# A change to a kernel

A Trainium2 kernel in raw Bass for eight cores. Each change is traced through the code before it is run; then its result is given, and at the end why.

## The inputs

From the reference program:

~~~python
kernel_name = 'mk_flamingo_gated_d1_seqx_r4_c58f4e'
~~~

The reference program's inputs, by name, type and shape, before any split over the cores:

~~~text
x: float32 [4, 1024, 256]
ctx_1024: float32 [4, 77, 256]
mask_BxS2_ff1: float32 [4, 77]
g_xattn: float32 [1]
g_ffn: float32 [1]
L0_xattn_wq: float32 [256, 256]
L0_xattn_wk: float32 [256, 256]
L0_xattn_wv: float32 [256, 256]
L0_xattn_ln_gamma: float32 [256]
L0_xattn_ln_beta: float32 [256]
L0_xattn_dense_w: float32 [256, 256]
L0_xattn_dense_b: float32 [256]
L0_ffn_wqkv: float32 [2, 256, 1536]
L0_ffn_q_scale: float32 [2, 64]
L0_ffn_k_scale: float32 [2, 64]
L0_ffn_wo: float32 [2, 512, 256]
L0_ffn_ln_g: float32 [2, 256]
L0_ffn_ln_b: float32 [2, 256]
L0_ffn_w1: float32 [2, 256, 1364]
L0_ffn_b1: float32 [2, 1364]
L0_ffn_w2: float32 [2, 682, 256]
L0_ffn_b2: float32 [2, 256]
~~~

## The kernel

This version passes the check below. Parts that the changes do not touch are left out, as marked.

~~~python
from contextlib import ExitStack
import numpy as np
import concourse.bass as bass
from concourse import mybir
from concourse.alu_op_type import AluOpType as ALU
ACT = mybir.ActivationFunctionType
AX = mybir.AxisListType
F32 = mybir.dt.float32
BF16 = mybir.dt.bfloat16
F32R = mybir.dt.float32r
P = 128
D = 256
DC = D // P
NB, S = 4, 1024
CTX = 77
LAYERS = 2
EPS5, EPS6 = 1e-5, 1e-6
XH, XD = 16, 16
XHC = P // XD
KVC = P + XHC
ROWS_OF_HEAD = S * XD // D
QT = S // P
H, HD = 8, 64
INNER = H * HD
HP = H // 2
HID = 682
MC = 114
NM = -(-HID // MC)
MW = [MC] * (NM - 1) + [HID - MC * (NM - 1)]
AW = DC * 3 * INNER + HP * D
MASKED = -1e30
LN_SCALE = 2.0 ** 20
NCORES = 8
T = 6
OWN = T - 1
FIRST_OUT = OWN * P
SECOND_AT = S - T * P
XHN = T * P // ROWS_OF_HEAD
GROUPS = ((1, 2), (3, 4, 5))
GMAX = max(len(g) for g in GROUPS)
NG = len(GROUPS)
XG = QT // 2
# ... lines 43 to 48 stand in the diff
    t = np.maximum(np.arange(T * P) + first_token, 0).astype(np.float32)
    freqs = (t[:, None] * inv[None, :]).astype(np.float32)
    freqs = np.concatenate([freqs, freqs], -1)
    base = ((half + np.float32(0.4 * HD)) / np.float32(1.4 * HD)).astype(np.float32)
    power = ((t - S // 2) / np.float32(64.0)).astype(np.float32)
    scale = (base[None, :] ** power[:, None]).astype(np.float32)
    scale = np.concatenate([scale, scale], -1)
    cos, sin = np.cos(freqs), np.sin(freqs)
    sign = np.concatenate([np.ones(HD // 2), -np.ones(HD // 2)]).astype(np.float32)
    t4 = np.stack([np.stack([cos * scale, sin * scale * sign], 1),
                   np.stack([cos / scale, sin / scale * sign], 1)], 1).astype(np.float32)
# ... lines 60 to 68 stand in the diff
def block_diagonal():
    f = np.arange(P)[:, None] // XD
    c = np.concatenate([np.arange(P) // XD, np.arange(XHC)])[None, :]
    return np.repeat((f == c).astype(np.float32)[:, None, :], DC, 1)
ROW = {"gamma": 0, "beta": D, "dense_b": 2 * D, "gates": 3 * D}
ROW["b2"] = ROW["gates"] + 2
ROW["qk_scale"] = ROW["b2"] + LAYERS * D
ROW_W = ROW["qk_scale"] + LAYERS * 2 * HD
COL = {"q_gamma": 0, "q_beta": DC, "mask": 2 * DC, "halo": 2 * DC + 1, "ln": 2 * DC + 2}
COL["b1"] = COL["ln"] + LAYERS * 2 * DC
COL_W = COL["b1"] + LAYERS * 2 * NM
def program(nc, ctx_in, x_seq, x_own, xw_in, dw, rows_in, cols_in, kv_rows_in, wqkv, wo, w1, w2,
            tables_in, masks_in, blocks_in, ident_in, out):
    ctx = ExitStack()
    with ctx:
        place = {"": -(-nc.sbuf_base // 64) * 64}
        def sb(name, shape, dt=F32, over=None, skip=0):
            words = int(np.prod(shape[1:])) * (2 if dt == BF16 else 4) // 4
            place[name] = place[over] + 4 * skip if over else place[""]
            if not over:
                place[""] += -(-words * 4 // 32) * 32
            return nc.alloc_sbuf_tensor_at(name, shape, dt, offset=place[name])
        def sem(name):
            return ctx.enter_context(nc.semaphore(name))
        def sems(names):
            return [sem(n) for n in names.split()]
        state = sb("state", [P, T, D])
        x1 = sb("x1", [P, T, D])
        ident = sb("ident", [P, P])
        identb = sb("identb", [P, P], BF16)
        rows = sb("rows", [P, ROW_W])
        cols = sb("cols", [P, COL_W])
        tanh_g = sb("tanh_g", [P, 2])
        attn_hi_sb = sb("attn_hi_sb", [P, AW], F32R)
        attn_lo_sb = sb("attn_lo_sb", [P, AW], F32R)
        attn_w = sb("attn_w", [P, AW], over="attn_lo_sb")
        w1_hi, w1_lo = (sb(n, [P, DC * 2 * HID], F32R) for n in ("w1_hi", "w1_lo"))
        w1_flat = sb("w1_flat", [P, DC * 2 * HID], over="w1_lo")
        w2_s = [sb(n, [MC, NM, D], F32R) for n in ("w2_hi", "w2_lo")]
        w2_in = sb("w2_in", [MC, NM, D], over="w2_lo")
        def attn_views(w):
            return (w[:, 0:DC * 3 * INNER].rearrange("p (c n) -> p c n", c=DC),
                    w[:, DC * 3 * INNER:AW].rearrange("p (c n) -> p c n", c=HP))
        def w1_view(w):
            return w[:, :].rearrange("p (c n) -> p c n", c=DC)
        wqkv_in, wo_in = attn_views(attn_w)
# ... lines 115 to 127 stand in the diff
        rn = sb("rn", [P, 2, 2 * H])
        khat = sb("khat", [P, INNER])
        rot = sb("rot", [P, 2, 2, INNER])
        qS = sb("qS", [P, 2, HP, P], F32R)
        negmax = sb("negmax", [P, 2, H])
        rowmax = sb("rowmax", [P, 2, H])
        lsum = sb("lsum", [P, 2, H])
        linv = sb("linv", [P, H])
        onorm = sb("onorm", [P, INNER])
        oT = sb("oT", [P, 2, HP, P], F32R)
        NMAX = GMAX * P
        shifted = sb("shifted", [P, T, P])
        fst = sb("fst", [P, GMAX, 2, 6])
        fmv = sb("fmv", [P, GMAX, 2])
        fve = sb("fve", [P, GMAX])
        frs = sb("frs", [P, GMAX])
        hn = sb("hn", [P, GMAX, D])
        hnT = sb("hnT", [P, DC, NMAX], over="rot")
        hnTh = sb("hnTh", [P, DC, NMAX], F32R, over="rot", skip=DC * NMAX)
        hnTl = sb("hnTl", [P, DC, NMAX], F32R, over="sq")
        hid = sb("hid", [P, NM, NMAX], over="values", skip=INNER)
        hidl = sb("hidl", [P, NM, NMAX], F32R, over="hid")
        hidh = sb("hidh", [P, NM, NMAX], F32R, over="probs")
        gel = sb("gel", [P, 2, NMAX], over="probs", skip=NM * NMAX)
        minus_half = sb("minus_half", [P, 8])
        half_log = sb("half_log", [P, 1])
        ones = sb("ones", [P, P])
        ps = [ctx.enter_context(nc.psum_tensor(f"ps{i}", [P, 512], F32)) for i in range(8)]
        xw = sb("xw", [P, DC, 3 * D], over="kH", skip=3840)
        dw_sb = sb("dw_sb", [P, DC, D], over="kH", skip=5376)
        kv_rows = sb("kv_rows", [CTX, 2, D], over="kL", skip=QT * D)
        gT = sb("gT", [P, D], over="sq")
        bT = sb("bT", [P, D], over="sq", skip=D)
        blocks = sb("blocks", [P, DC, KVC], over="kL", skip=QT * D + 2 * D)
# ... lines 162 to 166 left out
        xq = sb("xq", [P, QT, D], over="kL")
# ... lines 168 to 171 left out
        qTs = sb("qTs", [P, DC, QT, P], over="values")
        att = sb("att", [P, XHN, QT, XD], over="pT")
        attT = sb("attT", [P, DC, XHN, ROWS_OF_HEAD], over="kH")
        kvh = sb("kvh", [CTX, 2, D], over="kH", skip=2048)
        kp = sb("kp", [CTX, D], over="kH", skip=2560)
        vp = sb("vp", [CTX, DC, KVC], over="kH", skip=2816)
        ctx_sb = sb("ctx_sb", [CTX, D], over="kH", skip=3328)
        ctxT = sb("ctxT", [P, DC, P], over="kH", skip=3584)
        zinv = sb("zinv", [P, QT, XHN], over="khat")
        NORM_TILES = {"lnx": (XG, 2), "lnq": (XG, 2), "lno": (YG, NYG), "lnf": (YG, NYG)}
        st_of, mv_of, ve_of, rs_of, nm_of = (
            {(t, k): sb(f"{t}{k}_{w}", [P, *((n,) + shape)]) for t, (n, groups) in NORM_TILES.items() for k in range(groups)}
            for w, shape in (("st", (6,)), ("mv", (2,)), ("ve", ()), ("rs", ()), ("nm", ())))
        assert place[""] <= nc.sbuf_top, place[""]
        d_ctx, d_xw, d_rows, d_cols, d_own, d_dense, d_blocks, d_small, d_attn_w, d_output_w, d_tab, d_ffn_w, d_out = sems(
            "d_ctx d_xw d_rows d_cols d_own d_dense d_blocks d_small d_attn_w d_output_w d_tab d_ffn_w d_out")
        d_xq = sems("d_xq0 d_xq1")
        d_shifted = [sem(f"d_shifted{t}") for t in range(T)]
        consts_set, half_log_set, vp_ones, column_zeroed, tanh_done, folded, tab_ready = sems(
            "consts_set half_log_set vp_ones column_zeroed tanh_done folded tab_ready")
        attn_hi, attn_lo, attn_lo_pool, w1_rounded, w1_split, w2_rounded, w2_split = sems(
            "attn_hi attn_lo attn_lo_pool w1_rounded w1_split w2_rounded w2_split")
        ctxT_ps, ctxT_ready, ctx_projected, ctx_stats, ctx_moments, ctx_var, ctx_rstd, ctx_normed, ctx_features = sems(
            "ctxT_ps ctxT_ready ctx_projected ctx_stats ctx_moments ctx_var ctx_rstd ctx_normed ctx_features")
        key_values_ps, key_values_ready = sems("key_values_ps key_values_ready")
        st_done, mv_done, ve_done, rs_done, std_inverted, normed = (
            {t: sem(f"{t}_{w}") for t in NORM_TILES}
            for w in ("stats", "moments", "var", "rstd", "std_inverted", "normed"))
        beta_added, xT_ps, xT_ready, queries_ps, xqT_ps, relu_ready, qprime_ready, attended = sems(
# ... lines 201 to 207 stand in the diff
            "k_squared k_summed k_clipped k_logged k_guessed k_newton")
        q_squared, q_summed, q_clipped, q_logged, q_guessed, q_newton = sems(
            "q_squared q_summed q_clipped q_logged q_guessed q_newton")
        q_prod, khat_ready, k_prod, qT_ps, kT_ps, q_hi, q_lo, k_hi, k_lo = sems(
            "q_prod khat_ready k_prod qT_ps kT_ps q_hi q_lo k_hi k_lo")
        scored, maxed, bias_ready, exped, pT_ps, pTA_ready, pTB_ready, pv_done = sems(
            "scored maxed bias_ready exped pT_ps pTA_ready pTB_ready pv_done")
        linv_ready, on_ready, oT_ps, oT_ready, oTlo_ready, wo_done, x_attn = sems(
            "linv_ready on_ready oT_ps oT_ready oTlo_ready wo_done x_attn")
        ffn_stats, ffn_moments, ffn_var, ffn_rstd, hn_ready, hnT_ps, hnT_ready, hnT_hi, hnT_lo0, hnT_lo1 = sems(
            "ffn_stats ffn_moments ffn_var ffn_rstd hn_ready hnT_ps hnT_ready hnT_hi hnT_lo0 hnT_lo1")
        expanded, gelu_ready, hid_ready, hid_hi, hid_lo, contracted, b2_added, summed_out = sems(
            "expanded gelu_ready hid_ready hid_hi hid_lo contracted b2_added summed_out")
        block = ctx.enter_context(nc.Block())
        HALF_SPLIT = ((0, 0), (0, 1), (1, 0))
        def f32(ap):
            return ap.bitcast(F32)
        def attn_parts():
            return [tuple(w[:, :, i * INNER:(i + 1) * INNER] for w in (wqkv_in, *wqkv_s)) for i in range(3)]\
                + [(wo_in, *wo_s)]
        def kv_before(l, t):
            return t if l == 0 else T + t - 1
        def q_before(l, t):
            return l * OWN + t - 1
        def first_tile(l):
            return 0 if l == 0 else 1
        def row(name, width, at=0, parts=P):
            return rows[0:parts, ROW[name] + at:ROW[name] + at + width]
        def col(name, at=0, width=1, parts=P):
            return cols[0:parts, COL[name] + at:COL[name] + at + width]
        def inputs_ready(l, t):
            return t + 1 if l == 0 else T + OWN * (l - 1) + t
        def k_bank(t):
            return ps[5] if t else ps[0]
        def kT_bank(t):
            return ps[5] if t else ps[2]
        def v_bank(t):
            return ps[6] if t else ps[1]
        def xT_bank(k, i):
            return ps[(0, 6)[k] + i]
        def queries_bank(k, i):
            return ps[(2, 6)[k] + i]
        def xqT_bank(k, i):
            return ps[(0, 2)[k] + i]
        def y_bank(t):
            return ps[(0, 1, 2, 3, 7, 4)[t]][:, 0:D]
        def group_width(g):
            return len(GROUPS[g]) * P
        def hnT_bank(g, c):
            return ps[6][:, c * group_width(g):(c + 1) * group_width(g)] if g == 0 else ps[5 - c][:, 0:group_width(g)]
        def hidden_bank(g, m, part):
            if g == 0:
                return ps[(5, 4, 0, 1, 2, 3)[m]][:, part * group_width(g):(part + 1) * group_width(g)]
            return ps[2 * (m % 2) + part][:, 0:group_width(g)]
        def output_bank(t):
# ... lines 263 to 268 stand in the diff
            sp.dma_start(xq[:, 0:XG, :], x_view[:, 0:XG, :]).then_inc(d_xq[0], 16)
            sp.dma_start(ident[:, :], ident_in).then_inc(d_ctx, 16)
            sp.dma_start(ctx_sb[:, :], ctx_in).then_inc(d_ctx, 16)
            sp.dma_start(xw[:, :, :], xw_in).then_inc(d_xw, 16)
            sp.dma_start(xq[:, XG:QT, :], x_view[:, XG:QT, :]).then_inc(d_xq[1], 16)
            sp.dma_start(cols[:, :], cols_in).then_inc(d_cols, 16)
            sp.dma_start(kv_rows[:, :, :], kv_rows_in.partition_broadcast(CTX)).then_inc(d_rows, 16)
            sp.dma_start(rows[:, :], rows_in.partition_broadcast(P)).then_inc(d_rows, 16)
            sp.dma_start(blocks[:, :, :], blocks_in).then_inc(d_blocks, 16)
            sp.dma_start(dw_sb[:, :, :], dw.rearrange("(c p) n -> p c n", p=P)).then_inc(d_dense, 16)
            sp.dma_start(state[:, :, :], x_own.rearrange("(w p) d -> p w d", p=P)).then_inc(d_own, 16)
            def load_qkv_weights(l):
                sp.dma_start(wqkv_in, wqkv[l].rearrange("(c p) n -> p c n", p=P)).then_inc(d_attn_w, 16)
            def load_output_weights(l):
                sp.dma_start(wo_in, wo[l].rearrange("(c p) n -> p c n", p=P)).then_inc(d_output_w, 16)
            def load_ffn_weights(l):
                sp.dma_start(w1_in, w1[l].rearrange("(c p) n -> p c n", p=P)).then_inc(d_ffn_w, 16)
                sp.dma_start(w2_in[0:MC, 0:NM - 1, :], w2[l][0:MC * (NM - 1), :].rearrange("(m p) n -> p m n", p=MC))\
                  .then_inc(d_ffn_w, 16)
                sp.dma_start(w2_in[0:MW[-1], NM - 1, :], w2[l][MC * (NM - 1):HID, :]).then_inc(d_ffn_w, 16)
            def load_shifted(l, t):
                half = slice(P, D)
                sp.wait_ge(x_attn, q_before(l, t) + 1)
                if l:
                    sp.wait_ge(hn_ready, q_before(l - 1, t) + 1)
                sp.dma_start(shifted[1:P - 1, t, :], state[0:P - 2, t, half]).then_inc(d_shifted[t], 16)
# ... lines 295 to 313 left out
                sp.dma_start(out_view[:, t - 1, :], x1[:, t, :]).then_inc(d_out, 16)
            sp.wait_ge(d_out, 16 * OWN)
        @block.gpsimd
        def _(pool):
            pool.dma_start(mask_sb[:, :, :, :], masks_in).then_inc(d_small, 16)
            pool.dma_start(identb[:, :], ident_in).then_inc(d_small, 16)
            pool.memset(f32(xT[:, 0, 1, 0:1]), 0.0)
            pool.memset(f32(xT[:, 1, 1, 0:1]), 0.0).then_inc(column_zeroed, 1)
            pool.memset(minus_half[:, :], -0.5).then_inc(consts_set, 1)
            pool.wait_ge(consts_set, 1)
            def inverse_std(t, k, done):
                pool.wait_ge(ve_done[t], k + 1)
                pool.tensor_tensor(rs_of[t, k][:, :], ve_of[t, k][:, :], minus_half[:, 0:NORM_TILES[t][0]], ALU.pow)\
                    .then_inc(done, 1)
            def rstd_and_shift(t, k):
                inverse_std(t, k, std_inverted[t])
                pool.wait_ge(std_inverted[t], k + 1)
                pool.tensor_tensor(nm_of[t, k][:, :], nm_of[t, k][:, :], rs_of[t, k][:, :], ALU.mult)\
                    .then_inc(rs_done[t], 1)
            rstd_and_shift("lnx", 0)
            rstd_and_shift("lnx", 1)
            rstd_and_shift("lnq", 0)
            pool.wait_ge(ctx_var, 1)
            pool.tensor_tensor(crs[:, :], cve[:, :], minus_half[0:CTX, 0:2], ALU.pow).then_inc(ctx_rstd, 1)
            rstd_and_shift("lnq", 1)
            pool.wait_ge(folded, 1)
# ... lines 340 to 345 stand in the diff
                    pool.wait_ge(attn_hi, 4 * l + i + 1)
                    pool.tensor_tensor(lo, loaded, f32(hi), ALU.subtract).then_inc(attn_lo_pool, 1)
            split_attn(0, (2, 1, 0))
            inverse_std("lno", 0, rs_done["lno"])
            inverse_std("lno", 1, rs_done["lno"])
            rstd_and_shift("lnf", 0)
            inverse_std("lno", 2, rs_done["lno"])
            rstd_and_shift("lnf", 1)
            rstd_and_shift("lnf", 2)
            def rotate_keys(l, t):
                n = kv_before(l, t)
                pool.wait_ge(khat_ready, n + 1)
                pool.wait_ge(kT_ps, n)
                src = khat[:, :].rearrange("p (h d) -> p h d", h=H)
                pool.tensor_tensor(rot[:, 1, 0, :].rearrange("p (h d) -> p h d", h=H), src,
                                   tab[:, l, t:t + 1, 1, 0, :].to_broadcast((P, H, HD)), ALU.mult)
                dst = rot[:, 1, 1, :].rearrange("p (h a e) -> p h a e", h=H, a=2)
                src = khat[:, :].rearrange("p (h a e) -> p h a e", h=H, a=2)
                for a in range(2):
                    ins = pool.tensor_tensor(
                        dst[:, :, 1 - a, :], src[:, :, a, :],
                        tab[:, l, t:t + 1, 1, 1, a * 32:a * 32 + 32].to_broadcast((P, H, 32)), ALU.mult)
                ins.then_inc(k_prod, 1)
            def split_w1(l, piece, pieces):
                width = DC * 2 * HID // pieces
                part = slice(piece * width, (piece + 1) * width)
# ... lines 372 to 375 left out
                pool.tensor_tensor(w1_lo[:, part], w1_flat[:, part], f32(w1_hi[:, part]), ALU.subtract)\
                    .then_inc(w1_split, 1)
            def split_w2(l):
                parts = ((slice(0, MC), slice(0, NM - 1)), (slice(0, MW[-1]), slice(NM - 1, NM)))
# ... lines 380 to 384 left out
                for i, (r, m) in enumerate(parts):
                    pool.wait_ge(w2_rounded, 2 * l + i + 1)
                    pool.tensor_tensor(w2_s[1][r, m, :], w2_in[r, m, :], f32(w2_s[0][r, m, :]),
                                       ALU.subtract).then_inc(w2_split, 1)
# ... lines 389 to 392 left out
            def split_hnT(l, g):
                pool.wait_ge(hnT_hi, (l * NG + g) * DC + 1)
                pool.tensor_tensor(hnTl[:, 0, 0:group_width(g)], hnT[:, 0, 0:group_width(g)],
                                   f32(hnTh[:, 0, 0:group_width(g)]), ALU.subtract).then_inc(hnT_lo0, 1)
# ... lines 397 to 402 left out
            def split_hid(l, g):
                width = len(GROUPS[g]) * P
                for m in range(NM):
                    pool.wait_ge(hid_hi, (l * NG + g) * NM + m + 1)
                    pool.tensor_tensor(hidl[0:MW[m], m, 0:width], hid[0:MW[m], m, 0:width],
                                       f32(hidh[0:MW[m], m, 0:width]), ALU.subtract).then_inc(hid_lo, 1)
            split_attn(0, (3,))
            pool.wait_ge(ones_set, 1)
# ... lines 411 to 436 left out
        def _(act):
# ... lines 438 to 483 left out
            def inner_input(k):
                for j in range(YG):
# ... lines 486 to 489 left out
                    if t == 0:
                        ins.then_inc(halo_normed, 1)
                        act.wait_ge(halo_normed, 1)
# ... lines 493 to 505 left out
                act.wait_ge(q_summed, n)
                act.wait_ge(q_prod, n + 1)
                act.activation(sq[:, 1, :], ps[4][:, :], ACT.Square).then_inc(q_squared, 1)
            def guess_rsqrt(l, n, half, clipped, logged, guessed):
                c = slice(half * H, half * H + H)
                act.wait_ge(clipped, n + 1)
                act.activation(lns[:, c], ssum[:, c], ACT.Ln, scale=LN_SCALE).then_inc(logged, 1)
                act.wait_ge(logged, n + 1)
                act.activation(y0[:, c], lns[:, c], ACT.Exp, scale=-0.5, bias=half_log[:, 0:1]).then_inc(guessed, 1)
            def guess_k(l, t):
                guess_rsqrt(l, kv_before(l, t), 0, k_clipped, k_logged, k_guessed)
            def guess_q(l, t):
                guess_rsqrt(l, q_before(l, t), 1, q_clipped, q_logged, q_guessed)
            def copy_v(l, t):
                act.wait_ge(v_proj, kv_before(l, t) + 1)
                act.activation(values[:, value_slot(l, t), :], v_bank(t)[:, :], ACT.Copy).then_inc(v_ready, 1)
            def round_q(l, t):
                n = q_before(l, t)
                for i in range(2):
                    own = slice(HD * i, HD * i + HD)
                    act.wait_ge(qT_ps, n + 1)
                    act.activation(qS[own, i, :, :], ps[4][own, :].rearrange("p (h t) -> p h t", h=HP), ACT.Copy)\
                       .then_inc(q_hi, 1)
            def round_k(l, t):
                n = kv_before(l, t)
                for i in range(2):
# ... lines 532 to 538 stand in the diff
                act.wait_ge(pT_ps, 2 * n)
                for i in range(4):
                    h = 4 * a + 2 * (i % 2) + i // 2
                    act.wait_ge(bias_ready, 4 * n + 2 * a + i // 2 + 1)
                    act.activation(probs[:, a, i, :], ps[2 * a + i // 2][:, (i % 2) * D:(i % 2 + 1) * D], ACT.Exp,
                                   scale=rn[:, t % 2, H + h:H + h + 1], bias=negmax[:, t % 2, h:h + 1],
                                   accum_out=lsum[:, t % 2, h:h + 1]).then_inc(exped, 1)
            def copy_pT(l, t, a):
                n = q_before(l, t)
                act.wait_ge(pT_ps, 2 * n + a + 1)
                act.wait_ge(pv_done, 2 * n)
                for i in range(2):
                    ins = act.activation(pT[:, a, 2 * i:2 * i + 2, :, :],
                                         ps[2 * a + i][:, :].rearrange("p (h b q) -> p h b q", h=2, b=2), ACT.Copy)
                ins.then_inc((pTA_ready, pTB_ready)[a], 1)
            def step(l, t):
                exps(l, t, 0)
                square_k(l, t + 1)
                exps(l, t, 1)
                guess_k(l, t + 1)
                copy_pT(l, t, 0)
                copy_pT(l, t, 1)
                square_q(l, t + 1)
                guess_q(l, t + 1)
                if t + 2 < T:
                    copy_hT(l, t + 2)
# ... lines 565 to 629 left out
        def _(pe):
# ... lines 631 to 687 left out
                        mm.then_inc(attT_ps, 1)
            def dense():
                heads = P // ROWS_OF_HEAD
                for t in range(T):
                    pe.wait_ge(d_dense, 16)
                    pe.wait_ge(d_rows, 32)
                    pe.wait_ge(attT_ready, t // 2 + 1)
                    for c in range(DC):
                        mm = pe.matmul(y_bank(t),
                                       attT[:, c, t * heads:(t + 1) * heads, :].rearrange("p h a -> p (h a)"),
                                       dw_sb[:, c, :], start=(c == 0), stop=False)
                    pe.wait_ge(ones_set, 1)
                    mm = pe.matmul(y_bank(t), ones[0:1, :], row("dense_b", D, parts=1), start=False, stop=True)
                    mm.then_inc(dense_done, 1)
            transposes_x(0)
            queries(0)
            transposes_x(1)
            project_context()
            queries(1)
            transposes_q(0)
            transposes_q(1)
            key_values()
            pe.wait_ge(key_values_ready, 1)
            attend(0)
            attend(1)
# ... lines 713 to 718 stand in the diff
                    pe.wait_ge(after, count)
                for c in range(DC):
                    mm = pe.transpose(ps[6][:, c * P:(c + 1) * P], state[:, t, c * P:(c + 1) * P], ident[:, :])
                mm.then_inc(hT_ps, 1)
            def project(l, t, i, bank, done):
                pe.wait_ge(hTlo_ready, kv_before(l, t) + 1)
                for c in range(DC):
                    at = t * P + 1 - c
                    for n, (a, b) in enumerate(HALF_SPLIT):
                        mm = pe.matmul(bank[:, :], xT[:, a, c, at:at + P], wqkv_s[b][:, c, i * INNER:(i + 1) * INNER],
                                       start=(c == n == 0), stop=(c == DC - 1 and n == 2))
                mm.then_inc(done, 1)
            def project_q(l, t):
                project(l, t, 0, ps[4], q_proj)
            def project_k(l, t):
                project(l, t, 1, k_bank(t), k_proj)
            def project_v(l, t):
                project(l, t, 2, v_bank(t), v_proj)
            def transpose_rotated(l, i, bank, done):
                for hp in range(HP):
                    for a in range(2):
                        mm = pe.matmul(bank[:, hp * P:(hp + 1) * P], rot[:, i, a, hp * P:(hp + 1) * P],
                                       ident[:, :], start=(a == 0), stop=(a == 1), is_transpose=True)
                mm.then_inc(done, 1)
            def transpose_q(l, t):
                pe.wait_ge(q_prod, q_before(l, t) + 1)
                pe.wait_ge(q_squared, q_before(l, t) + 1)
                transpose_rotated(l, 0, ps[4], qT_ps)
            def transpose_k(l, t):
                pe.wait_ge(k_prod, kv_before(l, t) + 1)
                transpose_rotated(l, 1, kT_bank(t), kT_ps)
            def score(l, t, a):
# ... lines 751 to 759 stand in the diff
                        pe.wait_ge(q_lo, 2 * n + i + 1)
# ... lines 761 to 770 stand in the diff
                    pe.wait_ge(exped, 8 * q_before(l, t) + 4 * a + 2 * (i // 2) + 2)
                    for b in range(2):
                        c = (2 * (i % 2) + b) * P
                        mm = pe.transpose(ps[2 * a + i // 2][:, c:c + P], probs[:, a, i, b * P:(b + 1) * P], ident[:, :])
                mm.then_inc(pT_ps, 1)
            def weigh(l, t, a):
                n = q_before(l, t)
                pe.wait_ge((pTA_ready, pTB_ready)[a], n + 1)
                pe.wait_ge(oTlo_ready, n)
                if a == 0:
                    pe.wait_ge(v_ready, kv_before(l, t) + 1)
                for i in range(4):
# ... lines 783 to 789 stand in the diff
                for hp in range(HP):
                    mm = pe.transpose(ps[7][:, hp * P:(hp + 1) * P], onorm[:, hp * P:(hp + 1) * P], ident[:, :])
                mm.then_inc(oT_ps, 1)
            def project_out(l, t):
                pe.wait_ge(attn_lo_pool, 4 + 2 * l)
                pe.wait_ge(oTlo_ready, q_before(l, t) + 1)
                for hp in range(HP):
                    for n, (a, b) in enumerate(HALF_SPLIT):
                        mm = pe.matmul(ps[6][:, 0:D], oT[:, a, hp, :], wo_s[b][:, hp, :],
                                       start=(hp == n == 0), stop=(hp == HP - 1 and n == 2))
                mm.then_inc(wo_done, 1)
            def step(l, t):
                score(l, t, 0)
                score(l, t, 1)
                project_k(l, t + 1)
                project_q(l, t + 1)
                if t > 1:
                    transpose_o(l, t - 1)
                transpose_p(l, t, 0)
                transpose_p(l, t, 1)
                if t > 1:
                    pe.wait_ge(v_ready, kv_before(l, t + 1) + 1)
                    project_out(l, t - 1)
                weigh(l, t, 0)
                if t + 2 < T:
                    if t > 1:
# ... lines 816 to 831 left out
            def expand(l, g, m):
# ... lines 833 to 835 left out
                for part, off in ((0, HID), (1, 0)):
                    bank = hidden_bank(g, m, part)
                    for c in range(DC):
                        pe.wait_ge((hnT_lo0, hnT_lo1)[c], base + 1)
                        w = slice(off + m * MC, off + m * MC + MW[m])
                        for n, (i, j) in enumerate(HALF_SPLIT):
                            mm = pe.matmul(bank[0:MW[m]], w1_s[i][:, c, w], (hnTh, hnTl)[j][:, c, 0:group_width(g)],
# ... lines 843 to 922 left out
        def _(dve):
            dve.memset(half_log[:, :], 0.5 * float(np.log(LN_SCALE))).then_inc(half_log_set, 1)
            dve.memset(ones[:, :], 1.0).then_inc(ones_set, 1)
# ... lines 926 to 951 left out
            def context_features():
# ... lines 953 to 955 left out
                for i in range(2):
                    dve.tensor_scalar(kvh[:, i, :], ps[4][0:CTX, i * D:(i + 1) * D], cmv[:, i, 0:1], crs[:, i:i + 1],
                                      ALU.subtract, ALU.mult).then_inc(ctx_normed, 1)
# ... lines 959 to 967 left out
                em = col("mask", parts=CTX)
# ... lines 969 to 972 left out
            def mask_key_values():
                dve.wait_ge(key_values_ps, 1)
                dve.wait_ge(d_blocks, 16)
                dve.tensor_tensor(kvs[:, :, :], ps[5][:, 0:DC * KVC].rearrange("p (c n) -> p c n", c=DC),
                                  blocks[:, :, :], ALU.mult).then_inc(key_values_ready, 1)
# ... lines 978 to 982 left out
            def divide(s):
                def heads(j):
                    return ps[4 + j][:, 0:DC * KVC].rearrange("p (c n) -> p c n", c=DC)
                own = [min(XHC, XHN - c * XHC) for c in range(DC)]
                for j in range(XG):
                    n = XG * s + j
                    dve.wait_ge(attended, n + 1)
                    for c in range(DC):
                        ins = dve.tensor_scalar(zinv[:, n, c * XHC:c * XHC + own[c]], heads(j)[:, c, P:P + own[c]], EPS6, None,
# ... lines 992 to 996 left out
                    for c in range(DC):
                        ins = dve.tensor_tensor(
                            att[:, c * XHC:c * XHC + own[c], n, :],
                            heads(j)[:, c, 0:own[c] * XD].rearrange("p (h e) -> p h e", h=own[c]),
                            zinv[:, n, c * XHC:c * XHC + own[c]].unsqueeze(2).to_broadcast((P, own[c], XD)), ALU.mult)
# ... lines 1002 to 1005 left out
            def centre(k):
                for j in range(YG):
                    t = k * YG + j
                    dve.scalar_tensor_tensor(out=x1[:, t, :], in0=y_bank(t), scalar=mv_of["lno", k][:, j, 0:1], in1=gT[:, :],
                                             op0=ALU.subtract, op1=ALU.mult).then_inc(y_centred, 1)
# ... lines 1011 to 1020 left out
            def scale_tables(l):
                dve.wait_ge(d_tab, 16)
                for i in range(2):
                    scale = row("qk_scale", HD, (l * 2 + i) * HD).unsqueeze(1)
                    for a in range(2):
                        ins = dve.tensor_tensor(tab[:, l, :, i, a, :], tab[:, 0, :, i, a, :],
                                                scale.to_broadcast((P, T, HD)), ALU.mult)
# ... lines 1028 to 1044 left out
            def split_hT(l, t):
                n = kv_before(l, t)
                dve.wait_ge(hT_ready, n + 1)
                part = slice(1 + t * P, 1 + (t + 1) * P)
                dve.tensor_tensor(xT[:, 1, :, part], ps[6][:, 0:D].rearrange("p (c t) -> p c t", c=DC),
                                  f32(xT[:, 0, :, part]), ALU.subtract).then_inc(hTlo_ready, 1)
            def split_oT(l, t):
                n = q_before(l, t)
                dve.wait_ge(oT_ps, n + 1)
                dve.tensor_copy(oT[:, 0, :, :], ps[7][:, :].rearrange("p (h t) -> p h t", h=HP)).then_inc(oT_ready, 1)
                dve.wait_ge(oT_ready, n + 1)
                dve.tensor_tensor(oT[:, 1, :, :], ps[7][:, :].rearrange("p (h t) -> p h t", h=HP),
                                  f32(oT[:, 0, :, :]), ALU.subtract).then_inc(oTlo_ready, 1)
            def sum_squares(l, n, half, squared, summed, clipped):
                c = slice(half * H, half * H + H)
# ... lines 1060 to 1068 left out
            def rotate(l, t, i, src, done):
                dve.tensor_tensor(rot[:, i, 0, :].rearrange("p (h d) -> p h d", h=H), src.rearrange("p (h d) -> p h d", h=H),
                                  tab[:, l, t:t + 1, i, 0, :].to_broadcast((P, H, HD)), ALU.mult)
# ... lines 1072 to 1086 left out
            def refine_rsqrt(l, t, n, half, guessed, newton, steps):
                c = slice(half * H, half * H + H)
# ... lines 1089 to 1093 left out
                dve.wait_ge(newton, steps * n + 2)
                dve.scalar_tensor_tensor(out=rn[:, t % 2, c], in0=yb[:, c], scalar=1.5, in1=y0[:, c],
                                         op0=ALU.add, op1=ALU.mult).then_inc(newton, 1)
                if half:
                    dve.wait_ge(newton, steps * n + 3)
                    dve.tensor_scalar(rn[:, t % 2, c], rn[:, t % 2, c], 8.0, None, ALU.mult).then_inc(newton, 1)
            def refine_k(l, t):
                refine_rsqrt(l, t, kv_before(l, t), 0, k_guessed, k_newton, 3)
            def refine_q(l, t):
                refine_rsqrt(l, t, q_before(l, t), 1, q_guessed, q_newton, 4)
            def normalise_keys(l, t):
                n = kv_before(l, t)
                dve.wait_ge(k_newton, 3 * n + 3)
                dve.wait_ge(k_prod, n)
                dve.tensor_tensor(khat[:, :].rearrange("p (h d) -> p h d", h=H),
                                  k_bank(t)[:, :].rearrange("p (h d) -> p h d", h=H),
                                  rn[:, t % 2, 0:H].unsqueeze(2).to_broadcast((P, H, HD)), ALU.mult).then_inc(khat_ready, 1)
            def split_q(l, t):
                n = q_before(l, t)
                for i in range(2):
                    own, other = (slice(HD * j, HD * j + HD) for j in (i, 1 - i))
                    dve.wait_ge(q_hi, 2 * n + i + 1)
                    dve.tensor_tensor(qS[other, i, :, :], ps[4][own, :].rearrange("p (h t) -> p h t", h=HP),
                                      f32(qS[own, i, :, :]), ALU.subtract).then_inc(q_lo, 1)
            def split_k(l, t):
                n = kv_before(l, t)
# ... lines 1120 to 1127 stand in the diff
                    heads = slice(4 * a + i, 4 * a + i + 3, 2)
                    dve.wait_ge(scored, 4 * n + 2 * a + i + 1)
                    dve.tensor_reduce(rowmax[:, t % 2, heads], ps[2 * a + i][:, :].rearrange("p (j k) -> p j k", j=2),
                                      AX.X, ALU.max, negate=True).then_inc(maxed, 1)
                    dve.wait_ge(maxed, 4 * n + 2 * a + i + 1)
                    dve.wait_ge(q_newton, 4 * n + 4)
                    dve.tensor_tensor(negmax[:, t % 2, heads], rowmax[:, t % 2, heads],
                                      rn[:, t % 2, H + heads.start:H + heads.stop:2], ALU.mult).then_inc(bias_ready, 1)
            def add_to_state(l, t):
                dve.wait_ge(wo_done, q_before(l, t) + 1)
                dve.tensor_tensor(state[:, t, :], ps[6][:, 0:D], state[:, t, :], ALU.add).then_inc(x_attn, 1)
            def normalise_o(l, t):
                n = q_before(l, t)
                dve.wait_ge(exped, 8 * n + 8)
                dve.reciprocal(linv[:, :], lsum[:, t % 2, :]).then_inc(linv_ready, 1)
                dve.wait_ge(linv_ready, n + 1)
                dve.wait_ge(pv_done, 2 * n + 2)
                dve.tensor_tensor(onorm[:, :].rearrange("p (h d) -> p h d", h=H),
                                  ps[7][:, :].rearrange("p (h d) -> p h d", h=H),
                                  linv[:, :].unsqueeze(2).to_broadcast((P, H, HD)), ALU.mult).then_inc(on_ready, 1)
            def tile_stats(l, g, which):
                dve.wait_ge(ffn_rstd, l * NG + g)
                for j in which:
                    t = GROUPS[g][j]
                    dve.wait_ge(x_attn, q_before(l, t) + 1)
                    dve.bn_stats(fst[:, j, 0, :], state[:, t, 0:P]).then_inc(ffn_stats, 1)
                    dve.wait_ge(d_shifted[t], (l + 1) * 48)
                    dve.bn_stats(fst[:, j, 1, :], shifted[:, t, :]).then_inc(ffn_stats, 1)
            def group_var(l, g):
                n, before = len(GROUPS[g]), q_before(l, GROUPS[g][0])
                dve.wait_ge(ffn_stats, 2 * (before + n))
                for j in range(n):
                    dve.bn_aggr(fmv[:, j, :], fst[:, j, :, :]).then_inc(ffn_moments, 1)
                dve.wait_ge(ffn_moments, before + n)
                dve.tensor_scalar(fve[:, 0:n], fmv[:, 0:n, 1], EPS5, None, ALU.add).then_inc(ffn_var, 1)
            def group_apply(l, g):
# ... lines 1164 to 1166 left out
                for j, t in enumerate(GROUPS[g]):
                    dve.tensor_scalar(hn[:, j, 0:P], state[:, t, 0:P], fmv[:, j, 0:1], frs[:, j:j + 1],
                                      ALU.subtract, ALU.mult)
                    dve.tensor_scalar(hn[:, j, P:D], shifted[:, t, :], fmv[:, j, 0:1], frs[:, j:j + 1],
                                      ALU.subtract, ALU.mult).then_inc(hn_ready, 1)
# ... lines 1172 to 1195 left out
            def round_hnT(l, g):
# ... lines 1197 to 1201 left out
                dve.tensor_tensor(hnTl[:, 1, 0:width], hnT[:, 1, 0:width], f32(hnTh[:, 1, 0:width]), ALU.subtract)\
# ... lines 1203 to 1213 left out
            def add_output(l, t):
# ... lines 1215 to 1219 left out
                else:
                    dve.wait_ge(x1_gated, t)
# ... lines 1222 to 1224 left out
            def gate_state(l, t):
                dve.wait_ge(b2_added, q_before(l, t) + 1)
                dve.scalar_tensor_tensor(out=x1[:, t, :], in0=state[:, t, :], scalar=tanh_g[:, 1:2], in1=x1[:, t, :],
                                         op0=ALU.mult, op1=ALU.add).then_inc(x1_gated, 1)
            def split_attn(l, i):
                loaded, hi, lo = attn_parts()[i]
                dve.wait_ge(attn_hi, 4 * l + i + 1)
                dve.tensor_tensor(lo, loaded, f32(hi), ALU.subtract).then_inc(attn_lo, 1)
# ... lines 1233 to 1316 left out
def kernel(x, ctx_1024, mask_BxS2_ff1, g_xattn, g_ffn, L0_xattn_wq, L0_xattn_wk, L0_xattn_wv, L0_xattn_ln_gamma,
# ... lines 1318 to 1321 left out
    x, context, mask = np.asarray(x), np.asarray(ctx_1024), np.asarray(mask_BxS2_ff1)
# ... lines 1323 to 1326 left out
    def columns(v, width):
        n = -(-v.size // width)
        c = np.zeros((n * width,), np.float32)
        c[:v.size] = v
        return np.concatenate([c.reshape(n, width), np.zeros((n, P - width), np.float32)], 1).T
    ln_cols = [columns(np.asarray(v)[l], P) for l in range(LAYERS) for v in (L0_ffn_ln_g, L0_ffn_ln_b)]
    b1_cols = [columns(np.asarray(L0_ffn_b1)[l][a * HID:(a + 1) * HID], MC) for l in range(LAYERS) for a in range(2)]
    shared = {"dw": np.asarray(L0_xattn_dense_w), "rows": rows, "wqkv": np.asarray(L0_ffn_wqkv), "wo": np.asarray(L0_ffn_wo),
              "w1": np.asarray(L0_ffn_w1), "w2": np.asarray(L0_ffn_w2), "blocks": block_diagonal(),
              "ident": np.eye(P, dtype=np.float32)}
    in_maps = []
    for core in range(NCORES):
# ... lines 1339 to 1346 left out
        halo = np.full((P, 1), 1.0 if second else 0.0, np.float32)
        own = x[b, SECOND_AT:] if second else np.concatenate([np.zeros((P, D), np.float32), x[b, :OWN * P]])
        in_maps.append(shared | {
            "ctx": context[b], "x_seq": x[b], "x_own": own,
            "xw": xw.reshape(DC, P, 3 * D).transpose(1, 0, 2),
            "cols": np.concatenate([columns(gamma_h, P), columns(beta_h, P), columns(mask[b], CTX), halo, *ln_cols, *b1_cols], 1),
# ... lines 1353 to 1367 left out
~~~

## The check

Each version is built for the chip and then run in the instruction-level simulator with its race detector on. The run must end, and the outputs must be finite and agree with the reference within bounds. A version can fail by a data race, a semaphore race, a deadlock, NaN or inf, wrong values, a read of memory that it has not written, or a refusal by the build. The simulator fills memory that was never written with NaN and refuses most reads of bytes that still belong to an earlier tile.

## Change 1, to the kernel above

~~~diff
--- before.py
+++ after.py
@@ -43,6 +43,7 @@
 W1_PIECES = 4
 YG = 2
 NYG = T // YG
+KS = 3
 def position_tables(first_token):
     half = np.arange(0, HD, 2, dtype=np.float32)
     inv = (np.float32(1.0) / np.float32(10000.0) ** (half / np.float32(HD))).astype(np.float32)
@@ -60,9 +61,10 @@
     return np.ascontiguousarray(t4.reshape(T, P, 2, 2, HD).transpose(1, 0, 2, 3, 4))
 def masks(second):
     q, k = np.arange(P)[:, None], np.arange(P)[None, :]
-    m = np.zeros((P, 2, 2, P), np.float32)
+    m = np.zeros((P, 3, 2, P), np.float32)
     m[:, :, 0] = np.where(k < q, MASKED, 0.0)[:, None]
     m[:, :, 1] = np.where(k > q, MASKED, 0.0)[:, None]
+    m[:, 2] = m[:, 2, ::-1]
     if not second:
         m[:, 0, 0] = MASKED
     return m
@@ -115,13 +117,14 @@
         wqkv_s, wo_s = zip(attn_views(attn_hi_sb), attn_views(attn_lo_sb))
         w1_in, w1_s = w1_view(w1_flat), (w1_view(w1_hi), w1_view(w1_lo))
         tab = sb("tab", [P, LAYERS, T, 2, 2, HD])
-        mask_sb = sb("mask_sb", [P, 2, 2, P], BF16)
+        mask_sb = sb("mask_sb", [P, 3, 2, P], BF16)
         XW = T * P + 2
         xT = sb("xT", [P, 2, DC, XW], F32R)
         probs = sb("probs", [P, 2, 4, 2 * P])
         pT = sb("pT", [P, 2, 4, 2, P])
-        kH = sb("kH", [P, 2, HP, T, P], F32R)
-        kL = sb("kL", [P, HP, T, P], F32R)
+        kH = sb("kH", [P, 2, HP, KS, P], F32R)
+        spare = sb("spare", [P, 2 * HP * KS * P])
+        kL = sb("kL", [P, 2, HP, KS, P], F32R)
         values = sb("values", [P, T, INNER])
         sq = sb("sq", [P, 2, INNER])
         ssum, lns, y0, ya, yb = (sb(n, [P, 2 * H]) for n in ("ssum", "lns", "y0", "ya", "yb"))
@@ -201,7 +204,7 @@
             "beta_added xT_ps xT_ready queries_ps xqT_ps relu_ready qprime_ready attended")
         z_sums_ready, z_ready, att_ready, attT_ps, attT_ready, dense_done, y_centred, x1_ready, x_ready = sems(
             "z_sums_ready z_ready att_ready attT_ps attT_ready dense_done y_centred x1_ready x_ready")
-        halo_normed, ones_set, x1_gated = sems("halo_normed ones_set x1_gated")
+        halo_normed, ones_set, x1_gated, halves_zeroed = sems("halo_normed ones_set x1_gated halves_zeroed")
         hT_ps, hT_ready, hTlo_ready, v_proj, k_proj, q_proj, v_ready = sems(
             "hT_ps hT_ready hTlo_ready v_proj k_proj q_proj v_ready")
         k_squared, k_summed, k_clipped, k_logged, k_guessed, k_newton = sems(
@@ -263,6 +266,13 @@
             return ps[{1: 7, 2: 6, 3: 7, 4: 0, 5: 1}[t]][:, 0:D]
         def value_slot(l, t):
             return t if l == 0 else max(t - 1, 0)
+        def key_slots(t):
+            before, own = (t - 1) % KS, t % KS
+            return slice(before, own + 1) if before < own else slice(own, before + 1, before - own)
+        def key_tile(t, b):
+            return t - 1 + b if (t - 1) % KS < t % KS else t - b
+        def mask_kind(t):
+            return 0 if t == 1 else 1 if (t - 1) % KS < t % KS else 2
         @block.sync
         def _(sp):
             x_view = x_seq.rearrange("(w p) d -> p w d", p=P)
@@ -340,6 +350,8 @@
             pool.wait_ge(d_own, 16)
             for t in range(T):
                 pool.tensor_tensor(state[:, t, :], state[:, t, :], bT[:, :], ALU.add).then_inc(beta_added, 1)
+            pool.wait_ge(key_values_ready, 1)
+            pool.memset(f32(kL[:, :, :, :, :]), 0.0).then_inc(halves_zeroed, 1)
             def split_attn(l, which):
                 for i in which:
                     loaded, hi, lo = attn_parts()[i]
@@ -532,7 +544,7 @@
                     own = slice(HD * i, HD * i + HD)
                     act.wait_ge(kT_ps, n + 1)
                     for j in (i, 1 - i):
-                        act.activation(kH[HD * j:HD * j + HD, i, :, t, :],
+                        act.activation(kH[HD * j:HD * j + HD, i, :, t % KS, :],
                                        kT_bank(t)[own, :].rearrange("p (h t) -> p h t", h=HP), ACT.Copy).then_inc(k_hi, 1)
             def exps(l, t, a):
                 n = q_before(l, t)
@@ -713,6 +725,7 @@
             transposes_att()
             dense()
             pe.wait_ge(d_small, 32)
+            pe.wait_ge(halves_zeroed, 1)
             def transpose_h(l, t, after, count):
                 pe.wait_ge(x_ready, inputs_ready(l, t))
                 if count:
@@ -751,9 +764,8 @@
                 n = q_before(l, t)
                 pe.wait_ge((pTA_ready, pTB_ready)[a], n)
                 for i in range(2):
-                    own = slice(HD * i, HD * i + HD)
                     bank = ps[2 * a + i]
-                    mask = mask_sb[:, min(t - 1, 1):min(t - 1, 1) + 1, :, :].rearrange("p x b k -> p x (b k)")
+                    mask = mask_sb[:, mask_kind(t):mask_kind(t) + 1, :, :].rearrange("p x b k -> p x (b k)")
                     pe.matmul(bank[:, :], identb[:, :], mask.to_broadcast((P, 2, D)), start=True, stop=False)
                     if a == 0:
                         pe.wait_ge(q_hi, 2 * n + i + 1)
@@ -761,10 +773,10 @@
                         pe.wait_ge(k_hi, 4 * kv_before(l, t) + 2 * i + 2)
                         pe.wait_ge(k_lo, 2 * kv_before(l, t) + i + 1)
                     for j in range(2):
-                        pe.matmul(bank[:, j * D:(j + 1) * D], qS[:, i, 2 * a + j, :], kH[:, i, 2 * a + j, t - 1:t + 1, :],
-                                  start=False, stop=False)
-                        mm = pe.matmul(bank[:, j * D:(j + 1) * D], qS[own, i, 2 * a + j, :],
-                                       kL[own, 2 * a + j, t - 1:t + 1, :], start=False, stop=(j == 1))
+                        pe.matmul(bank[:, j * D:(j + 1) * D], qS[:, i, 2 * a + j, :],
+                                  kH[:, i, 2 * a + j, key_slots(t), :], start=False, stop=False)
+                        mm = pe.matmul(bank[:, j * D:(j + 1) * D], qS[:, i, 2 * a + j, :],
+                                       kL[:, i, 2 * a + j, key_slots(t), :], start=False, stop=(j == 1))
                     mm.then_inc(scored, 1)
             def transpose_p(l, t, a):
                 for i in range(4):
@@ -783,7 +795,7 @@
                     h = 4 * a + 2 * (i % 2) + i // 2
                     for b in range(2):
                         mm = pe.matmul(ps[7][:, h * HD:(h + 1) * HD], pT[:, a, i, b, :],
-                                       values[:, value_slot(l, t - 1 + b), h * HD:(h + 1) * HD], start=(b == 0), stop=(b == 1))
+                                       values[:, value_slot(l, key_tile(t, b)), h * HD:(h + 1) * HD], start=(b == 0), stop=(b == 1))
                 mm.then_inc(pv_done, 1)
             def transpose_o(l, t):
                 pe.wait_ge(on_ready, q_before(l, t) + 1)
@@ -1120,8 +1132,8 @@
                 for i in range(2):
                     own = slice(HD * i, HD * i + HD)
                     dve.wait_ge(k_hi, 4 * n + 2 * i + 2)
-                    dve.tensor_tensor(kL[own, :, t, :], kT_bank(t)[own, :].rearrange("p (h t) -> p h t", h=HP),
-                                      f32(kH[own, i, :, t, :]), ALU.subtract).then_inc(k_lo, 1)
+                    dve.tensor_tensor(kL[own, i, :, t % KS, :], kT_bank(t)[own, :].rearrange("p (h t) -> p h t", h=HP),
+                                      f32(kH[own, i, :, t % KS, :]), ALU.subtract).then_inc(k_lo, 1)
             def row_max(l, t, a):
                 n = q_before(l, t)
                 for i in range(2):
~~~

### Trace

1. Hunks in order.
- `KS = 3` is a new ring depth.
- `masks`: three kinds instead of two, the third with its two key blocks swapped.
- SBUF: `mask_sb` gets 3 kinds, `kH` and `kL` get `KS` slots, `kL` gets a half index, and `spare` is new.
- A semaphore `halves_zeroed`.
- Helpers `key_slots`, `key_tile`, `mask_kind`.
- Pool: a wait on `key_values_ready` and a memset of `kL`.
- ACT `round_k` writes slot `t % KS`.
- PE waits on `halves_zeroed` after `dense()`.
- `score`: mask kind, slots, and a full 128-row `kL` product.
- `weigh`: values by `key_tile`.
- DVE `split_k` writes `kL[own, i, :, t % KS, :]`.

2. Layout in words per partition. Old `kH` was 2·4·6·128 = 6144 and `kL` 4·6·128 = 3072. New `kH` is 2·4·3·128 = 3072, `spare` 3072, `kL` 2·4·3·128 = 3072. So `kL` starts 6144 words after `kH`, as before. The printed overlays of `kH` end at 5376 + 512 = 5888, within `kH` plus `spare`. Those of `kL` end at 2048 + 512 + 272 = 2832, below 3072. Among these, no overlay reaches a new neighbour.

3. Space. The growth is `mask_sb`, 1024 to 1536 bytes, so 512 bytes. Main terms in words: `state`/`x1` 3072, `ident`/`identb` 192, `rows` 1544, `cols`/`tanh_g` 48, attention weights 8192, `w1` 5456, `w2` 3072, `tab` 3072, `mask_sb` 384, `xT` 3080, `probs`/`pT` 4096, the key buffers 9216, `values` 3072, `sq` 1024.
   The rest: five statistics and `rn` 112, `khat` 512, `rot` 2048, `qS` 1024, four small 56, `onorm` 512, `oT` 1024, `shifted` 768, FFN statistics 64, `hn` 768, constants 144, norm tiles 512. The sum is 53064 words, 212256 bytes. The Trainium skill's SBUF page gives about 208 KiB usable on trn2, that is 212992. The slack is 736 bytes, less the start offset and any small tiles in the omitted allocation lines. It is tight but not shown to overflow.

4. Can the memset hit live data? Pool does `pool.wait_ge(key_values_ready, 1)`, then zeroes all of `kL`. The region held `xq`, `kv_rows` and `blocks`. `blocks` is last read by the very `tensor_tensor` that carries `.then_inc(key_values_ready, 1)`. PE issues `transposes_q(0)`, `transposes_q(1)`, then `key_values()`, and `dve.wait_ge(key_values_ps, 1)` precedes that DVE instruction. PE's x transposes, issued before `key_values()`, wait for ACT's reads of `xq`, and DVE's own reads come before its increment, so the reads of `xq` are over. `kv_rows` belongs to `context_features`, which feeds `key_values`. The place of `kvs` is in omitted lines, so nothing printed puts it in `kL`.

5. Could the new Pool wait deadlock? It stands after the lnx, lnq and `crs` work and after the beta additions. Later Pool work includes weight splitting and lno/lnf, and the printed chain to `key_values_ready` (context projection, query transposes, block masking) uses none of it. PE waits on `halves_zeroed` only after `dense()`, long after issuing `key_values()`. No printed cycle exists. The semaphore has one increment and one waiter, so its meaning is unambiguous.

6. Is the memset ordered before the first `split_k` and `score`? PE passes `halves_zeroed` before the layer transposes; `kT_ps` comes later, then ACT's `k_hi`, then DVE `dve.wait_ge(k_hi, 4 * n + 2 * i + 2)`. Every `kL` write and read is downstream. The operand is a contiguous fp32 view in SBUF with four free dimensions, within the 4-D form, and GpSimd may write SBUF. The f32 view of an F32R tensor is also how the `xT` column is cleared.

7. Slots by hand. `t=1`: before 0, own 1, slice(0,2). `t=2`: slice(1,3). `t=3`: before 2, own 0, slice(0,3,2), slots 0 and 2, so tiles 3 then 2. `t=4`: 0,1. `t=5`: 1,2. `key_tile(3,0)` = 3 and `key_tile(3,1)` = 2, which matches, and `weigh` pairs transposed block `b` with that value tile. `mask_kind(3)` = 2 puts the causal block first. In `masks`, the reversed self-assignment swaps the two blocks; numpy handles the overlap, and kind 0 is overwritten separately for first cores. Each slice yields 2·128 = 256 columns, equal to `D`.

8. Does ring reuse overwrite a key tile still being read? Tile `t+1` takes the slot of `t-2`, whose last reader is `score(l, t-1)`. PE's `step(l, t)` issues `score(l, t, 0)` and `score(l, t, 1)` before `project_k(l, t + 1)`, and the key transpose needs that projection. ACT writes only after `act.wait_ge(kT_ps, n + 1)`. For `t=2`, tile 3 enters slot 0 after score 2; score 1 was the last reader of tile 0. For `t=4`, tile 5 enters slot 2 after score 4, and tile 2 was last used at score 3. DVE's `kL` write follows `k_hi`. In-order PE completion closes the hazard.

9. Layer change. Layer 1 starts at tile 1, slot 1, which held layer 0's tile 4, read by scores 4 and 5. Tile 1 needs the FFN output of layer 0, and that FFN puts `hid` over `values` slots 1 upward and `hidh` over `probs`, so the attention must be over. The FFN waits themselves are omitted.

   Layer 1, `t=1` reads slot 0, now layer 0's tile 3 instead of tile 0. On first cores kind 0 masks that block. On second cores the window starts at token 256 and output is wanted from 640, which is tile 3; the altered tile 1 attention output reaches its own tile and the first shifted row of tile 2 only. Slot 0 is finite in any case.

10. The product. `qS[own]` holds the high part and `qS[other]` the low part; `kH[:, i]` holds the key's high part in both halves. The new second product is q_hi·k_lo plus q_lo·0, because `split_k` writes only `kL[own, i]` and the other half stays zero. Nothing printed overlays `kL` after the prologue. `pe.wait_ge(q_lo, 2 * n + i + 1)` precedes the wider read of `qS`. Moving and stationary operands both start at partition 0 with 128 rows, so the shapes agree.

11. Weighing: no printed line breaks. The riskiest new access is the memset of `kL` over the prologue's inputs, closed by `pool.wait_ge(key_values_ready, 1)` behind PE's in-order transposes. The remaining doubts are the narrow space margin and the omitted overlay lines. The forecast is a pass.

Verdict before the run: it passes the check (chance of passing: 83 in 100).

### Result

The version passed the check. It also gave the right result on a Trainium2 chip.

## Why change 1 passed

A near version failed with a data race:

~~~text
RaceCondition: Serialization hazard (Pool instruction with Q7 core 4 writing SBUF partitions 64-79 then Pool instruction with Q7 core 0 writing SBUF partitions 64-79): the earlier instruction is Pool instruction #25 and engine Pool is only synchronized with Pool instructions through #19 when the current instruction issues; two Q7 cores both reading, or both writing, the same 16 SBUF partitions at the same time can corrupt data and hang the Pool engine (seen on trn2 hardware). Make the Pool engine wait for the earlier instruction's completion before it issues the current one.
Earlier instruction:
[cut]
~~~

From that version to this one:

~~~diff
--- before.py
+++ after.py
@@ -352,6 +352,5 @@
                 pool.tensor_tensor(state[:, t, :], state[:, t, :], bT[:, :], ALU.add).then_inc(beta_added, 1)
             pool.wait_ge(key_values_ready, 1)
-            for i in range(2):
-                pool.memset(f32(kL[HD * (1 - i):HD * (1 - i) + HD, i, :, :, :]), 0.0).then_inc(halves_zeroed, 1)
+            pool.memset(f32(kL[:, :, :, :, :]), 0.0).then_inc(halves_zeroed, 1)
             def split_attn(l, which):
                 for i in which:
@@ -727,5 +726,5 @@
             dense()
             pe.wait_ge(d_small, 32)
-            pe.wait_ge(halves_zeroed, 2)
+            pe.wait_ge(halves_zeroed, 1)
             def transpose_h(l, t, after, count):
                 pe.wait_ge(x_ready, inputs_ready(l, t))
~~~

The place most easily broken is the new Pool memset of `kL`, issued right after the six `state` additions on all 128 partitions. What keeps it right is the operand: `f32(kL[:, :, :, :, :])` starts at partition 0, so each Q7 core gets the same 16 partitions that it had in the additions, and one core works through its own share in order.

The near version cleared the halves separately. At `i = 0`, `HD * (1 - i)` is 64, so that memset starts at partition 64 and core 0 takes 64-79. In a full-height instruction core 4 takes them. The message names exactly that: core 4 writing 64-79, then core 0 writing 64-79. Likely pair: instruction #25 is the last `state` addition and the later one is that `i = 0` memset; the message is cut and names neither.

`pool.wait_ge(key_values_ready, 1)` is a wait on a DVE increment and did not cover #25: Pool was synchronised only through #19. The two instructions write different tensors, so shared bytes are not the issue.

The GPSIMD page supports its ground: consecutive Pool instructions are no barrier between cores.

The trace in hindsight. The recounts hold, 53064 words and 736 bytes of slack included. Steps 4 and 6 decided it by picking out the memset, and steps 7, 8 and 10 soundly close the ring and the wider product. But step 4 tests only whether live bytes are overwritten; no step asks which Q7 core serves which partitions beside the `state` additions, which is what separates the near version. The operand's start at partition 0 is the missing reason.

The pass settles the doubts on space and overlays for this version. Step 3 rested on omitted allocations, step 4 on the unseen place of `kvs`, and step 9 on omitted FFN waits.

To carry over. When a change adds a Pool compute instruction, compare its start partition with those of its Pool neighbours. If a different start puts another Q7 core on the same 16 partitions, both reading or both writing, look for a wait on the earlier instruction's completion, even when the two touch different tensors.
